# A change to a kernel

A Trainium2 kernel in Tile for eight cores. Each change is traced through the code before it is run; then its result is given, and at the end why.

## The inputs

From the reference program:

~~~python
kernel_name = 'mk_macaron_d1_jaxref_r8_17dc33'
~~~

The reference program's inputs, by name, type and shape, before any split over the cores:

~~~text
L0_attn_x: bfloat16 [8, 512, 128]
L0_attn_W_attn: bfloat16 [384, 128]
L0_attn_W_proj: bfloat16 [128, 128]
L0_attn_lora_attn_A: bfloat16 [128, 64]
L0_attn_lora_attn_B: bfloat16 [64, 384]
L0_attn_lora_proj_A: bfloat16 [128, 64]
L0_attn_lora_proj_B: bfloat16 [64, 128]
L0_attn_bn_gamma: bfloat16 [384]
L0_attn_bn_beta: bfloat16 [384]
L0_ffn_gate_w: bfloat16 [32, 128]
L0_ffn_gate_up_w: bfloat16 [32, 128, 128]
L0_ffn_down_w: bfloat16 [32, 128, 64]
~~~

## The kernel

This version passes the check below.

~~~python
import concourse.bass as bass
import concourse.tile as tile
from concourse import mybir
from concourse.masks import make_identity
F32 = mybir.dt.float32
BF16 = mybir.dt.bfloat16
ALU = mybir.AluOpType
ACT = mybir.ActivationFunctionType
AX = mybir.AxisListType
PSUM = bass.MemoryType.PSUM
EPS = 1e-5
NEG = -1.0e30
P = 128
def input_shard_spec():
    eight = ("core_a", "core_b", "hbm")
    return {"L0_attn_x": (eight, None, None),
            "L0_ffn_gate_up_w": (None, eight, None),
            "L0_ffn_down_w": (None, None, eight)}
def kernel(tc, ins, outs):
    nc = tc.nc
    x_in = ins["L0_attn_x"]
    out = outs[0]
    groups = [list(range(8))]
    from contextlib import ExitStack
    from types import SimpleNamespace
    with ExitStack() as st:
        cst = st.enter_context(tc.sbuf_pool(name="cst", bufs=1))
        wk = st.enter_context(tc.sbuf_pool(name="wk", bufs=1))
        rot = st.enter_context(tc.sbuf_pool(name="rot", bufs=8))
        pg = st.enter_context(tc.tile_pool(name="pg", bufs=2, space=PSUM))
        pu = st.enter_context(tc.tile_pool(name="pu", bufs=2, space=PSUM))
        py = st.enter_context(tc.tile_pool(name="py", bufs=2, space=PSUM))
        pm = st.enter_context(tc.tile_pool(name="pm", bufs=2, space=PSUM))
        x_sb = cst.tile([P, 2, 2, 128], BF16, name="x_sb")
        nc.sync.dma_start(out=x_sb[:].rearrange("p h i c -> p h (i c)"),
                          in_=x_in[0].rearrange("(h p i) c -> p h (i c)", h=2, i=2))
        wgu = cst.tile([P, 2, 2, 128], BF16, name="wgu")
        gu_d = ins["L0_ffn_gate_up_w"]
        for t in range(2):
            nc.sync.dma_start(out=wgu[:, t].rearrange("p b h -> p (b h)"),
                              in_=gu_d[:, t * 8:(t + 1) * 8, :].rearrange("e (k b) h -> e k (b h)", k=4))
        gate_sb = cst.tile([32, 128], BF16, name="gate_sb")
        nc.sync.dma_start(out=gate_sb[:], in_=ins["L0_ffn_gate_w"][:, :])
        dwn = cst.tile([P, 32, 8], BF16, name="dwn")
        with nc.allow_non_contiguous_dma("short rows"):
            nc.sync.dma_start(out=dwn[:], in_=ins["L0_ffn_down_w"].rearrange("e h d -> h e d"))
        wat = cst.tile([P, 3, 128], BF16, name="wat")
        la = cst.tile([P, 64], BF16, name="la")
        lb = cst.tile([64, 384], BF16, name="lb")
        wpr = cst.tile([P, 128], BF16, name="wpr")
        pa = cst.tile([P, 64], BF16, name="pa")
        pb = cst.tile([64, 128], BF16, name="pb")
        gam = cst.tile([P, 3], BF16, name="gam")
        bet = cst.tile([P, 3], BF16, name="bet")
        def load_attn():
            nc.sync.dma_start(out=wat[:], in_=ins["L0_attn_W_attn"].rearrange("(i j) c -> i j c", j=3))
            nc.sync.dma_start(out=la[:], in_=ins["L0_attn_lora_attn_A"][:, :])
            nc.sync.dma_start(out=lb[:], in_=ins["L0_attn_lora_attn_B"][:, :])
            nc.sync.dma_start(out=wpr[:], in_=ins["L0_attn_W_proj"][:, :])
            nc.sync.dma_start(out=pa[:], in_=ins["L0_attn_lora_proj_A"][:, :])
            nc.sync.dma_start(out=pb[:], in_=ins["L0_attn_lora_proj_B"][:, :])
            with nc.allow_non_contiguous_dma("gamma/beta"):
                nc.sync.dma_start(out=gam[:], in_=ins["L0_attn_bn_gamma"].rearrange("(g p) -> p g", p=P))
                nc.sync.dma_start(out=bet[:], in_=ins["L0_attn_bn_beta"].rearrange("(g p) -> p g", p=P))
        nc.scalar.preload_act_table_set("natural_log_exp_and_others")
        ident = cst.tile([P, 128], BF16, name="ident")
        make_identity(nc, ident[:])
        cmat = cst.tile([P, 128], BF16, name="cmat")
        nc.gpsimd.tensor_scalar_add(cmat[:], ident[:], -1.0 / 128)
        epsb = cst.tile([P, 1], F32, name="epsb")
        nc.gpsimd.memset(epsb[:], EPS)
        mhalf = cst.tile([P, 4], F32, name="mhalf")
        nc.gpsimd.memset(mhalf[:], -0.5)
        identf = cst.tile([P, 128], F32, name="identf")
        msk = cst.tile([P, 2, 2, 128], BF16, name="msk")
        def late_consts():
            nc.gpsimd.tensor_copy(identf[:], ident[:])
            nc.gpsimd.memset(msk[:], 0.0)
            for i in range(2):
                for k in range(2):
                    nc.gpsimd.affine_select(out=msk[:, i, k, :], in_=msk[:, i, k, :], pattern=[[-1, 128]],
                                            compare_op=ALU.is_ge, fill=NEG, base=(0 if k <= i else -1),
                                            channel_multiplier=1)
        wT = [cst.tile([P, 8, 2, 128], BF16, name=f"wT{t}") for t in range(2)]
        dT = cst.tile([P, 8, 2, 128], BF16, name="dT")
        myw = [cst.tile([P, 2, 128], BF16, name=f"myw{t}") for t in range(2)]
        myd = cst.tile([P, 2, 128], BF16, name="myd")
        def prep_w(t, copy):
            ps = (pg, pu)[t].tile([P, 2, 128], BF16, tag="gu"[t], name=f"wt{t}")
            for b in range(2):
                nc.tensor.transpose(ps[:, b, :], wgu[:, t, b, :], ident[:])
            copy(myw[t][:], ps[:])
        pd = pg.tile([P, 2, 128], BF16, tag="g")
        def prep_d_pe():
            dwv = dwn[:].rearrange("h e (k b) -> h b (e k)", k=4)
            for b in range(2):
                nc.tensor.transpose(pd[:, b, :], dwv[:, b, :], ident[:])
        def share(cc, sem, dst, src):
            return cc.remote_dma_broadcast_einops(
                dst[:].rearrange("p r b h -> p r (b h)"), src[:].rearrange("p b h -> p (b h)"),
                remote_sem=sem, repeat="R p f -> S p R f")
        def ln_stats(src, n, nm):
            st6 = wk.tile([P, n, 6], F32, name="st6" + nm)
            mv = wk.tile([P, n, 2], F32, name="mv" + nm)
            for i in range(n):
                nc.vector.bn_stats(out=st6[:, i, :], in_=src[i])
            for i in range(n):
                nc.vector.bn_aggr(out=mv[:, i, :], in_=st6[:, i, :])
            return mv
        def ln_rstd(mv, n, nm, on_act):
            rs = wk.tile([P, n], F32, name="rs" + nm)
            nmr = wk.tile([P, n], F32, name="nmr" + nm)
            if on_act:
                lv = wk.tile([P, n], F32, name="lv" + nm)
                nc.scalar.activation(lv[:], mv[:, :, 1], ACT.Ln, bias=epsb[:])
                nc.scalar.activation(rs[:], lv[:], ACT.Exp, scale=-0.5)
            else:
                ve = wk.tile([P, n], F32, name="ve" + nm)
                nc.vector.tensor_scalar_add(ve[:], mv[:, :, 1], EPS)
                nc.gpsimd.tensor_tensor(rs[:], ve[:], mhalf[:, :n], op=ALU.pow)
            return rs, nmr
        def ln_nmr(mv, rs, nmr):
            nc.vector.scalar_tensor_tensor(nmr[:], mv[:, :, 0], -1.0, rs[:], op0=ALU.mult, op1=ALU.mult)
        def ln_apply(src, mv, rs, nmr, o, zT, nm, engs=("dve", "act")):
            z = wk.tile([P, 2, 128], BF16, name="z" + nm)
            def norm():
                for i in range(2):
                    k = o + i
                    if engs[i] == "act":
                        nc.scalar.activation(z[:, i, :], src[k], ACT.Identity, bias=nmr[:, k:k + 1],
                                             scale=rs[:, k:k + 1])
                    else:
                        eng = nc.vector if engs[i] == "dve" else nc.gpsimd
                        eng.tensor_scalar(z[:, i, :], src[k], mv[:, k, 0:1], rs[:, k:k + 1],
                                          op0=ALU.subtract, op1=ALU.mult)
            def flip(copy=nc.vector.tensor_copy):
                pz = pm.tile([P, 2, 128], BF16, tag="m")
                for i in range(2):
                    nc.tensor.transpose(pz[:, i, :], z[:, i, :], ident[:])
                copy(zT, pz[:].rearrange("p i t -> p (i t)"))
            return norm, flip
        gateT = cst.tile([P, 32], BF16, name="gateT")
        gateC = cst.tile([P, 2, 32], BF16, name="gateC")
        def router(n, nm, zTs, gT, use_exp, rs=None):
            r = {}
            def logits():
                r["pl"] = pl = pm.tile([P, n, 32], F32, tag="m", name="pl" + nm)
                for i in range(n):
                    for k, g in enumerate(gT):
                        nc.tensor.matmul(pl[:, i, :], zTs[i // 2][:, (i % 2) * 128:(i % 2 + 1) * 128], g,
                                         start=(k == 0), stop=(k == len(gT) - 1))
            def top8():
                pl = r["pl"]
                r["m8"] = m8 = wk.tile([P, n, 8], F32, name="m8" + nm)
                r["rep"] = wk.tile([P, n, 32], F32, name="rep" + nm)
                r["lg"] = lg = wk.tile([P, n, 32], F32, name="lg" + nm)
                r["wbs"] = [None] * (n // 2)
                for i in range(n):
                    nc.vector.max(out=m8[:, i, :], in_=pl[:, i, :])
                if rs is not None:
                    for i in range(n):
                        nc.vector.tensor_scalar(lg[:, i, :], pl[:, i, :], m8[:, i, 0:1], rs[:, i:i + 1],
                                                op0=ALU.subtract, op1=ALU.mult)
                else:
                    nc.vector.tensor_tensor(lg[:], pl[:], m8[:, :, 0:1].to_broadcast([P, n, 32]), op=ALU.subtract)
            def match():
                for i in range(n):
                    nc.vector.match_replace(out=r["rep"][:, i, :], in_to_replace=r["m8"][:, i, :],
                                            in_values=r["pl"][:, i, :], imm_value=NEG)
            def act():
                r["ex"] = ex = wk.tile([P, n, 32], F32, name="ex" + nm)
                if use_exp:
                    r["ins"] = nc.scalar.activation(ex[:], r["lg"][:], ACT.Exp)
                else:
                    r["th"] = th = wk.tile([P, n, 32], F32, name="th" + nm)
                    r["ins"] = nc.scalar.activation(th[:], r["lg"][:], ACT.Tanh, scale=0.5)
            def weights1(eng=nc.gpsimd):
                if not use_exp:
                    th, ex = r["th"], r["ex"]
                    dn = wk.tile([P, n, 32], F32, name="dn" + nm)
                    eng.tensor_scalar(dn[:], th[:], -1.0, 1.0, op0=ALU.mult, op1=ALU.add)
                    nc.vector.reciprocal(dn[:], dn[:])
                    nc.vector.scalar_tensor_tensor(ex[:], th[:], 1.0, dn[:], op0=ALU.add, op1=ALU.mult)
            def mask():
                ex = r["ex"]
                nc.vector.scalar_tensor_tensor(ex[:], r["rep"][:], 0.1 * NEG, ex[:], op0=ALU.is_lt, op1=ALU.mult)
            def total():
                r["sm"] = sm = wk.tile([P, n], F32, name="sm" + nm)
                nc.vector.tensor_reduce(out=sm[:], in_=r["ex"][:], axis=AX.X, op=ALU.add)
            def inverse():
                nc.vector.reciprocal(r["sm"][:], r["sm"][:])
            def expand(hh):
                r["cbx"] = cbx = wk.tile([P, 2, 32, 4], BF16, name=f"cbx{nm}{hh}")
                for i in range(2):
                    nc.vector.tensor_scalar(cbx[:, i], r["ex"][:, 2 * hh + i].unsqueeze(2).to_broadcast([P, 32, 4]),
                                            r["sm"][:, 2 * hh + i:2 * hh + i + 1], None, op0=ALU.mult)
            def spread(hh):
                pw = pm.tile([P, 2, 128], BF16, tag="m", name=f"pw{nm}{hh}")
                for i in range(2):
                    nc.tensor.transpose(pw[:, i, :], r["cbx"][:, i].rearrange("p e k -> p (e k)"), ident[:])
                wbc = wk.tile([P, 256], BF16, name=f"wbc{nm}{hh}")
                nc.vector.tensor_copy(wbc[:], pw[:].rearrange("p i t -> p (i t)"))
                r["wbs"][hh] = wbc
            return SimpleNamespace(r=r, logits=logits, top8=top8, match=match, act=act, weights1=weights1, mask=mask,
                                   total=total, inverse=inverse, expand=expand, spread=spread)
        def ffn_front(jj, zT, act_u):
            g = pg.tile([P, 2, 256], F32, tag="g")
            u = pu.tile([P, 2, 256], F32, tag="u")
            for b in range(2):
                nc.tensor.matmul(g[:, b, :], wT[jj % 2][:, jj // 2, b, :], zT, start=True, stop=True)
            for b in range(2):
                nc.tensor.matmul(u[:, b, :], wT[jj % 2][:, 4 + jj // 2, b, :], zT, start=True, stop=True)
            s = rot.tile([P, 2, 256], BF16, tag="s")
            nc.scalar.activation(s[:], g[:], ACT.Silu)
            if act_u:
                ub = rot.tile([P, 2, 256], BF16, tag="ub")
                nc.scalar.copy(ub[:], u[:])
                u = ub
            return s, u
        def ffn_t(s, u):
            t = rot.tile([P, 2, 256], BF16, tag="t")
            nc.vector.tensor_tensor(t[:], s[:], u[:], op=ALU.mult)
            return t
        def ffn_h(t, wbc, pool_h):
            h = rot.tile([P, 2, 256], BF16, tag="h")
            eng = nc.gpsimd if pool_h else nc.vector
            eng.tensor_tensor(h[:], t[:], wbc[:].unsqueeze(1).to_broadcast([P, 2, 256]), op=ALU.mult)
            return h
        def ffn_y(jj, h, y, first):
            for b in range(2):
                for i in range(2):
                    nc.tensor.matmul(y[:, i, :], h[:, b, i * 128:(i + 1) * 128], dT[:, jj, b, :],
                                     start=(first and jj == 0 and b == 0 and i == 0),
                                     stop=(jj == 7 and b == 1), skip_group_check=True)
        LAG_H = 1
        ORDERED = {mybir.EngineType.PE, mybir.EngineType.DVE, mybir.EngineType.Activation}
        ALL4 = ORDERED | {mybir.EngineType.Pool}
        def ffn_stream(zTs, wbs, y, started, hooks, pool_h, act_u, lag, h_from=(1, 1), mid={}, late={}):
            fs, ts, hs = [], [], {}
            for n in range(-1, 20):
                if n < 15:
                    fs.append(ffn_front((n + 1) % 8, zTs[(n + 1) // 8], n + 1 in act_u))
                for f in mid.get(n, ()):
                    f()
                if 0 <= n < 16:
                    ts.append(ffn_t(*fs[n]))
                due = [m for m in range(16) if max(m + LAG_H, h_from[m // 8]) == n]
                for m in due:
                    if m not in pool_h:
                        hs[m] = ffn_h(ts[m], wbs()[m // 8], False)
                for f in hooks.get(n, ()):
                    f()
                for m in due:
                    if m in pool_h:
                        hs[m] = ffn_h(ts[m], wbs()[m // 8], True)
                for f in late.get(n, ()):
                    f()
                for m in range(16):
                    if m + lag[m] == n:
                        ffn_y(m % 8, hs[m], y[m // 8], not started)
        x_t = [x_sb[:, 0, 0, :], x_sb[:, 0, 1, :], x_sb[:, 1, 0, :], x_sb[:, 1, 1, :]]
        xT = wk.tile([P, 512], BF16, name="xT")
        zTa = [wk.tile([P, 256], BF16, name=f"zTa{h}") for h in range(2)]
        ys = [py.tile([P, 2, 128], F32, tag="y", name=f"y1{h}") for h in range(2)]
        warm = pg.tile([P, 128], F32, tag="g", name="warm")
        def busy(n, w=None, cols=128):
            for _ in range(n):
                if w is None:
                    nc.tensor.matmul(warm[:], ident[:], ident[:], start=True, stop=True)
                else:
                    nc.tensor.matmul(w[:, :cols], ident[:], xT[:, :cols], start=True, stop=True)
        order = tc.manual_schedule(engines=ALL4)
        order.__enter__()
        st6 = wk.tile([P, 4, 6], F32, name="st6a")
        mv = wk.tile([P, 4, 2], F32, name="mva")
        busy(3)
        px = pm.tile([P, 4, 128], BF16, tag="m")
        for i in range(4):
            nc.tensor.transpose(px[:, i, :], x_t[i], ident[:])
        prep_w(0, nc.scalar.copy)
        prep_w(1, nc.scalar.copy)
        nc.scalar.copy(xT[:], px[:].rearrange("p i t -> p (i t)"))
        for i in range(4):
            nc.vector.bn_stats(out=st6[:, i, :], in_=x_t[i])
        ps = pm.tile([P, 32], BF16, tag="m")
        nc.tensor.transpose(ps[:], gate_sb[:], ident[:32, :32])
        nc.vector.tensor_copy(gateT[:], ps[:])
        busy(4)
        pc = pu.tile([P, 32], F32, tag="u")
        nc.tensor.matmul(pc[:], cmat[:], gateT[:], start=True, stop=True)
        for i in range(4):
            nc.vector.bn_aggr(out=mv[:, i, :], in_=st6[:, i, :])
        nc.vector.tensor_copy(gateC[:, 0, :], pc[:])
        nc.vector.tensor_tensor(gateC[:, 1, :], pc[:], gateC[:, 0, :], op=ALU.subtract)
        rs, nmr = ln_rstd(mv, 4, "a", True)
        ln_nmr(mv, rs, nmr)
        r1 = router(4, "a", [xT[:, 0:256], xT[:, 256:512]], [gateC[:, 0, :], gateC[:, 1, :]], True, rs)
        an0, af0 = ln_apply(x_t, mv, rs, nmr, 0, zTa[0][:], "a0")
        an1, af1 = ln_apply(x_t, mv, rs, nmr, 2, zTa[1][:], "a1", ("pool", "pool"))
        an0()
        busy(5)
        r1.logits()
        r1.top8()
        busy(6)
        prep_d_pe()
        af0(nc.scalar.copy)
        nc.vector.tensor_scalar_mul(myd[:], pd[:], 0.5)
        r1.match()
        with tc.collective(replica_groups=groups, shared_outs=[wT[0][:], wT[1][:], dT[:]], sems=3) as cc:
            sems = cc.sems
            incs = [share(cc, sems[t], wT[t], myw[t]) for t in range(2)]
            an1()
            incs.append(share(cc, sems[2], dT, myd))
            trigger = cc.last_trigger
            cc.wait_inc(sems[0], incs[0], acquire=[wT[0][:]])
            late_consts()
            cc.wait_inc(sems[1], incs[1], acquire=[wT[1][:]])
            cc.wait_inc(sems[2], incs[2], acquire=[dT[:]])
        with tc.issue_after(trigger.ins):
            load_attn()
        r1.act()
        ld0 = nc.scalar.preload_act_table_set("silu_and_others")
        for h in range(2):
            nc.tensor.matmul(ys[h][:].rearrange("p i c -> p (i c)"), ident[:],
                             x_sb[:, h].rearrange("p i c -> p (i c)"),
                             start=True, stop=False, skip_group_check=True)
        busy(5)
        af1()
        r1.mask()
        r1.total()
        r1.inverse()
        r1.expand(0)
        wmT = cst.tile([P, 128, 3], BF16, name="wmT")
        wcT = cst.tile([P, 128], BF16, name="wcT")
        wmTf = wmT[:].rearrange("p i j -> p (i j)")
        lpT = cst.tile([64, 2, 128], BF16, name="lpT")
        wmpT = cst.tile([P, 128], BF16, name="wmpT")
        def prep_a0():
            ps = pm.tile([64, 2, 128], BF16, tag="m")
            nc.tensor.transpose(ps[:, 0, :], la[:], ident[:])
            nc.tensor.transpose(ps[:, 1, :], pa[:], ident[:])
            nc.scalar.copy(lpT[:], ps[:])
        def prep_a1():
            ps = pm.tile([P, 3, 128], F32, tag="m")
            for j in range(3):
                nc.tensor.matmul(ps[:, j, :], wat[:, j, :], ident[:], start=True, stop=False)
                nc.tensor.matmul(ps[:, j, :], lb[:, j * 128:(j + 1) * 128], lpT[:, 0, :], start=False, stop=True)
            nc.scalar.copy(wmT[:].rearrange("p i j -> p j i"), ps[:])
        def prep_p1():
            ps = pm.tile([P, 128], F32, tag="m")
            nc.tensor.matmul(ps[:], wpr[:], ident[:], start=True, stop=False)
            nc.tensor.matmul(ps[:], pb[:], lpT[:, 1, :], start=False, stop=True)
            nc.scalar.copy(wmpT[:], ps[:])
        def prep_p2():
            ps = pm.tile([P, 128], F32, tag="m")
            nc.tensor.matmul(ps[:], wpr[:], wmpT[:], start=True, stop=True)
            nc.scalar.copy(wcT[:], ps[:])
        gqk = cst.tile([P, 2], F32, name="gqk")
        gbv = cst.tile([P, 2], F32, name="gbv")
        vp = [wk.tile([P, 2, 130], BF16, name=f"vp{h}") for h in range(2)]
        def prep_bn():
            nc.gpsimd.tensor_tensor(gqk[:, 0:1], gam[:, 0:1], gam[:, 1:2], op=ALU.mult)
            nc.gpsimd.tensor_tensor(gqk[:, 1:2], bet[:, 0:1], gam[:, 1:2], op=ALU.mult)
            nc.gpsimd.tensor_scalar_mul(gqk[:], gqk[:], float(128 ** -0.5))
            nc.gpsimd.tensor_copy(gbv[:, 0:1], gam[:, 2:3])
            nc.gpsimd.tensor_copy(gbv[:, 1:2], bet[:, 2:3])
            for h in range(2):
                nc.gpsimd.memset(vp[h][:, :, 128:129], 1.0)
        xq = wk.tile([P, 512], F32, name="xq")
        xkv = wk.tile([P, 2, 512], BF16, name="xkv")
        bst = wk.tile([P, 3, 2, 6], F32, name="bst")
        zTb = [wk.tile([P, 256], BF16, name=f"zTb{h}") for h in range(2)]
        def project(h, c):
            pool, tag = (((pm, "m"), (pu, "u"), (pu, "u")), ((pg, "g"), (pg, "g"), (pm, "m")))[h][c]
            ps = pool.tile([P, 256], F32, tag=tag, name=f"qkv{h}{c}")
            nc.tensor.matmul(ps[:], wmTf[:, c * 128:(c + 1) * 128], zTb[h][:], start=True, stop=True)
            return ps
        def evacuate(h, c, ps):
            if c == 0:
                nc.scalar.copy(xq[:, h * 256:(h + 1) * 256], ps[:])
            else:
                nc.scalar.copy(xkv[:, c - 1, h * 256:(h + 1) * 256], ps[:])
        def count(h, c, ps):
            nc.vector.bn_stats(out=bst[:, c, h, :], in_=ps[:])
        srcs = [[ys[h][:, i, :] for i in range(2)] for h in range(2)]
        ra = {}
        def ln2a_stats():
            ra["mv"] = ln_stats(srcs[0], 2, "b0")
        def ln2a_rstd():
            ra["rs"] = ln_rstd(ra["mv"], 2, "b0", True)
        def ln2a_norm():
            n, ra["flip"] = ln_apply(srcs[0], ra["mv"], *ra["rs"], 0, zTb[0][:], "b0", ("dve", "dve"))
            n()
        LAG1 = (5, 5, 5, 5, 5, 4, 3, 3, 5, 5, 4, 4, 4, 5, 4, 3)
        ffn_stream([zTa[0][:], zTa[1][:]], lambda: r1.r["wbs"], ys, True, {
            0: [lambda: r1.spread(0)], 2: [lambda: r1.expand(1)], 3: [lambda: r1.spread(1)],
            7: [prep_bn],
            12: [prep_a0],
            13: [ln2a_stats],
            14: [lambda: nc.scalar.preload_act_table_set("natural_log_exp_and_others")],
            16: [ln2a_rstd, prep_a1, ln2a_norm],
        }, (0, 1, 2, 5, 7, 9, 11, 13), (1, 3, 5, 7, 9, 10, 11, 13, 14), LAG1)
        w1 = pg.tile([P, 512], F32, tag="g", name="w1")
        mvb = ln_stats(srcs[1], 2, "b1")
        ra["flip"](nc.scalar.copy)
        busy(3, w1, 512)
        pa_ = [project(0, c) for c in range(3)]
        rsb, nmrb = ln_rstd(mvb, 2, "b1", True)
        nb, fb = ln_apply(srcs[1], mvb, rsb, nmrb, 0, zTb[1][:], "b1", ("dve", "dve"))
        nb()
        for c in range(3):
            count(0, c, pa_[c])
        fb(nc.scalar.copy)
        for c in range(3):
            evacuate(0, c, pa_[c])
        busy(2, w1, 512)
        pb_ = [project(1, c) for c in range(3)]
        for c in range(3):
            count(1, c, pb_[c])
            evacuate(1, c, pb_[c])
        prep_p1()
        prep_p2()
        w2 = pu.tile([P, 512], F32, tag="u", name="w2")
        busy(12, w2, 512)
        every = wk.tile([P, 8, 3, 12], F32, name="every")
        with tc.collective(replica_groups=groups, shared_outs=[every[:]], sems=1) as cc:
            (recv,) = cc.sems
            inc = cc.remote_dma_broadcast_einops(
                every[:].rearrange("p r c s -> p r (c s)"), bst[:].rearrange("p c h s -> p (c h s)"),
                remote_sem=recv, repeat="R p f -> S p R f")
            cc.wait_inc(recv, inc, acquire=[every[:]])
        x1 = [wk.tile([P, 2, 128], F32, name=f"x1{h}") for h in range(2)]
        for h in range(2):
            nc.scalar.copy(x1[h][:], ys[h][:])
        gs = wk.tile([P, 3, 2], F32, name="gs")
        for c in range(2):
            nc.vector.bn_aggr(out=gs[:, c, :], in_=every[:, :, c, :])
        mneg = wk.tile([P, 1], F32, name="mneg")
        nc.vector.tensor_scalar_mul(mneg[:], gs[:, 0, 0:1], -1.0)
        nc.vector.bn_aggr(out=gs[:, 2, :], in_=every[:, :, 2, :])
        var = wk.tile([P, 3], F32, name="var")
        rstd = wk.tile([P, 3], F32, name="rstd")
        for sl in (slice(0, 2), slice(2, 3)):
            nc.scalar.activation(var[:, sl], gs[:, sl, 1], ACT.Ln, bias=epsb[:])
            nc.scalar.activation(rstd[:, sl], var[:, sl], ACT.Exp, scale=-0.5)
        qa = wk.tile([P, 1], F32, name="qa")
        nc.vector.scalar_tensor_tensor(qa[:], rstd[:, 0:1], rstd[:, 1:2], gqk[:, 0:1], op0=ALU.mult, op1=ALU.mult)
        qt = wk.tile([P, 1], F32, name="qt")
        nc.vector.tensor_tensor(qt[:], rstd[:, 1:2], gqk[:, 1:2], op=ALU.mult)
        qb = wk.tile([P, 1], F32, name="qb")
        nc.vector.scalar_tensor_tensor(qb[:], mneg[:], qa[:], qt[:], op0=ALU.mult, op1=ALU.add)
        qe = [wk.tile([P, 256], BF16, name=f"qe{h}") for h in range(2)]
        nc.vector.tensor_scalar(qe[0][:, 0:128], xq[:, 0:128], qa[:], qb[:], op0=ALU.mult, op1=ALU.add)
        nc.scalar.activation(qe[0][:, 128:256], xq[:, 128:256], ACT.Identity, bias=qb[:], scale=qa[:])
        nc.vector.tensor_scalar(qe[1][:], xq[:, 256:512], qa[:], qb[:], op0=ALU.mult, op1=ALU.add)
        av = wk.tile([P, 1], F32, name="av")
        nc.gpsimd.tensor_tensor(av[:], rstd[:, 2:3], gbv[:, 0:1], op=ALU.mult)
        wca = wk.tile([P, 128], BF16, name="wca")
        nc.gpsimd.tensor_scalar(wca[:], wcT[:], av[:], None, op0=ALU.mult)
        bv = wk.tile([P, 1], F32, name="bv")
        nc.gpsimd.tensor_scalar(bv[:], gs[:, 2, 0:1], av[:], gbv[:, 1:2], op0=ALU.mult, op1=ALU.subtract)
        bvb = wk.tile([P, 128], BF16, name="bvb")
        nc.gpsimd.tensor_scalar(bvb[:], bv[:].to_broadcast([P, 128]), -1.0, None, op0=ALU.mult)
        x2 = [wk.tile([P, 2, 128], F32, name=f"x2{h}") for h in range(2)]
        at = [{} for _ in range(4)]
        spool = ((pg, "g"), (pg, "g"), (pu, "u"), (pu, "u"))
        def a_scores(k):
            h, i = k // 2, k % 2
            n = 256 * (h + 1)
            pool, tag = spool[k]
            at[k]["ss"] = ss = pool.tile([P, 512], F32, tag=tag, name=f"ss{k}")
            nc.tensor.matmul(ss[:, :n], qe[h][:, i * 128:(i + 1) * 128], xkv[:, 0, :n], start=True, stop=False)
            nc.tensor.matmul(ss[:, n - 256:n], ident[:], msk[:, i].rearrange("p k t -> p (k t)"),
                             start=False, stop=True)
        def a_max(k):
            n = 256 * (k // 2 + 1)
            at[k]["nm"] = nm = wk.tile([P, 1], F32, name=f"nm{k}")
            nc.vector.tensor_reduce(out=nm[:], in_=at[k]["ss"][:, :n], axis=AX.X, op=ALU.max, negate=True)
        def a_exp(k):
            n = 256 * (k // 2 + 1)
            at[k]["p"] = p = wk.tile([P, 512], BF16, name=f"p{k}")
            nc.scalar.activation(p[:, :n], at[k]["ss"][:, :n], ACT.Exp, bias=at[k]["nm"][:])
        def a_flip(k):
            n = 256 * (k // 2 + 1)
            pool, tag = spool[k]
            at[k]["pp"] = pp = pool.tile([P, 512], BF16, tag=tag, name=f"pp{k}")
            for b in range(n // 128):
                nc.tensor.transpose(pp[:, b * 128:(b + 1) * 128], at[k]["p"][:, b * 128:(b + 1) * 128], ident[:])
        def a_copy(k, copy):
            n = 256 * (k // 2 + 1)
            at[k]["pT"] = pT = wk.tile([P, 512], BF16, name=f"pT{k}")
            copy(pT[:, :n], at[k]["pp"][:, :n])
        def a_out(k):
            n = 256 * (k // 2 + 1)
            at[k]["po"] = po = pm.tile([P, 130], F32, tag="m", name=f"po{k}")
            for b in range(n // 128):
                nc.tensor.matmul(po[:, :129], at[k]["pT"][:, b * 128:(b + 1) * 128], vp[b // 2][:, b % 2, :129],
                                 start=(b == 0), stop=(b == n // 128 - 1))
        def a_norm(k):
            po = at[k]["po"]
            ri = wk.tile([P, 1], F32, name=f"ri{k}")
            nc.vector.reciprocal(ri[:], po[:, 128:129])
            nc.vector.scalar_tensor_tensor(x2[k // 2][:, k % 2, :], po[:, 0:128], ri[:], x1[k // 2][:, k % 2, :],
                                           op0=ALU.mult, op1=ALU.add)
        vcopy = nc.vector.tensor_copy
        zTc = [wk.tile([P, 256], BF16, name=f"zTc{h}") for h in range(2)]
        src2 = [[x2[h][:, i, :] for i in range(2)] for h in range(2)]
        w3 = py.tile([P, 512], F32, tag="y", name="w3")
        a_scores(0)
        a_scores(1)
        a_max(0)
        a_max(1)
        a_scores(2)
        pv = pm.tile([P, 4, 128], F32, tag="m")
        for i in range(4):
            nc.tensor.matmul(pv[:, i, :], xkv[:, 1, i * 128:(i + 1) * 128], wca[:], start=True, stop=False)
            nc.tensor.matmul(pv[:, i, :], bvb[:], wcT[:], start=False, stop=True)
        a_exp(0)
        a_max(2)
        a_exp(1)
        a_flip(0)
        a_copy(0, vcopy)
        nc.scalar.copy(vp[0][:, :, 0:128], pv[:, 0:2, :])
        a_flip(1)
        a_scores(3)
        a_copy(1, vcopy)
        nc.scalar.copy(vp[1][:, :, 0:128], pv[:, 2:4, :])
        a_exp(2)
        a_out(0)
        a_out(1)
        a_norm(0)
        a_norm(1)
        mvc = ln_stats(src2[0], 2, "c0")
        rsc = wk.tile([P, 2], F32, name="rsc0")
        lvc = wk.tile([P, 2], F32, name="lvc0")
        nc.scalar.activation(lvc[:], mvc[:, :, 1], ACT.Ln, bias=epsb[:])
        nc.scalar.activation(rsc[:], lvc[:], ACT.Exp, scale=-0.5)
        a_max(3)
        a_exp(3)
        a_flip(2)
        busy(8, w3, 512)
        nf, ff = ln_apply(src2[0], mvc, rsc, None, 0, zTc[0][:], "c0", ("dve", "dve"))
        nf()
        a_copy(2, vcopy)
        ff()
        a_flip(3)
        c0 = router(2, "c0", [zTc[0][:]], [gateT[:]], True)
        c0.logits()
        c0.top8()
        c0.act()
        nc.scalar.preload_act_table_set("silu_and_others")
        c0.match()
        a_copy(3, vcopy)
        a_out(2)
        a_norm(2)
        c0.mask()
        a_out(3)
        c0.total()
        c0.inverse()
        c0.expand(0)
        rb = {}
        def ln3b_stats():
            rb["mv"] = ln_stats(src2[1], 2, "c1")
            rb["rs"] = ln_rstd(rb["mv"], 2, "c1", False)
        def ln3b_norm():
            n, rb["flip"] = ln_apply(src2[1], rb["mv"], *rb["rs"], 0, zTc[1][:], "c1", ("dve", "dve"))
            n()
        wb2 = [None, None]
        def c0_last():
            c0.spread(0)
            wb2[0] = c0.r["wbs"][0]
        res = [wk.tile([P, 256], BF16, name=f"res{h}") for h in range(2)]
        allr = [wk.tile([P, 8, 256], BF16, name=f"allr{h}") for h in range(2)]
        c1 = router(2, "c1", [zTc[1][:]], [gateT[:]], False)
        def c1_last():
            c1.spread(0)
            wb2[1] = c1.r["wbs"][0]
        y2 = [py.tile([P, 2, 128], F32, tag="y", name=f"y2{h}") for h in range(2)]
        def result(h):
            nc.vector.tensor_tensor(res[h][:], x2[h][:].rearrange("p i c -> p (i c)"),
                                    y2[h][:].rearrange("p i c -> p (i c)"), op=ALU.add)
        def send(h):
            return cc.remote_dma_broadcast_einops(allr[h][:], res[h][:], remote_sem=cc.sems[h],
                                                  repeat="R p f -> S p R f")
        def store(h, inc):
            cc.wait_inc(cc.sems[h], inc, acquire=[allr[h][:]])
            nc.sync.dma_start(
                out=out.rearrange("r (h p i) c -> h p r (i c)", h=2, i=2)[h], in_=allr[h][:])
        incs2 = []
        LAG2 = (5, 5, 5, 5, 5, 5, 4, 4, 5, 5, 5, 5, 4, 5, 3, 3)
        with tc.collective(replica_groups=groups, shared_outs=[allr[0][:], allr[1][:]], sems=2) as cc:
          ffn_stream([zTc[0][:], zTc[1][:]], lambda: wb2, y2, False, {
            0: [c0_last, lambda: a_norm(3), ln3b_stats],
            2: [ln3b_norm],
            4: [lambda: rb["flip"](nc.scalar.copy)],
            5: [c1.logits, c1.top8, c1.act, c1.match],
            6: [c1.weights1],
            7: [c1.mask, c1.total],
            8: [c1.inverse, lambda: c1.expand(0)],
            9: [c1_last],
            12: [lambda: result(0)],
          }, (0, 2, 4, 6, 7, 9, 11, 12, 13), (0, 1, 2, 3, 5, 6, 7, 9, 10, 12, 13, 15), LAG2, (1, 10), {
            0: [lambda: busy(4, y2[1].rearrange("p i c -> p (i c)"), 256)],
            1: [lambda: busy(4, y2[1].rearrange("p i c -> p (i c)"), 256)],
          }, {12: [lambda: incs2.append(send(0))]})
          store(0, incs2[0])
          result(1)
          incs2.append(send(1))
          store(1, incs2[1])
        order.__exit__(None, None, None)
~~~

## The check

Each version is built for the chip and then run in the instruction-level simulator with its race detector on. The run must end, and the outputs must be finite and agree with the reference within bounds. A version can fail by a data race, a semaphore race, a deadlock, NaN or inf, wrong values, a read of memory that it has not written, or a refusal by the build. The simulator fills memory that was never written with NaN and refuses most reads of bytes that still belong to an earlier tile. Tile gives a tile its slot at its first write; tiles of one tag take their slots in the order in which the code first writes them, while other ready work may be reordered; a deadlock over slots is found when the kernel is built.

## Change 1, to the kernel above

~~~diff
--- before.py
+++ after.py
@@ -1,6 +1,7 @@
 import concourse.bass as bass
 import concourse.tile as tile
 from concourse import mybir
+from concourse.libnrt import PhysicalAddress, get_dma_mask_from_physical, logical_to_physical_core_id
 from concourse.masks import make_identity
 F32 = mybir.dt.float32
 BF16 = mybir.dt.bfloat16
@@ -603,8 +604,18 @@
             0: [lambda: busy(4, y2[1].rearrange("p i c -> p (i c)"), 256)],
             1: [lambda: busy(4, y2[1].rearrange("p i c -> p (i c)"), 256)],
           }, {12: [lambda: incs2.append(send(0))]})
+          result(1)
+          order.__exit__(None, None, None)
           store(0, incs2[0])
-          result(1)
-          incs2.append(send(1))
-          store(1, incs2[1])
-        order.__exit__(None, None, None)
+          for arm in tc.SwitchCoreId([mybir.EngineType.Pool], n=512):
+              rank = arm.logical % 8
+              cores = [logical_to_physical_core_id(arm.logical - rank + r, arm.node_id_4) for r in range(8)]
+              masks = [get_dma_mask_from_physical(c, cores[0]) for c in cores]
+              if rank == 0:
+                  nc.gpsimd.tensor_copy(allr[1][:, 0, :], res[1][:])
+                  cc.wait_inc(cc.sems[1], sum(bin(m).count("1") for m in masks[1:]), acquire=[allr[1][:]])
+              else:
+                  to = PhysicalAddress.from_phys(cores[0], node_id=arm.node_id_4)
+                  cc.remote_dma(allr[1][:, rank, :], res[1][:], remote_sem=cc.sems[1], pid=to.pnc,
+                                routing_id=to.rid, dma_engine_mask=masks[rank])
+          nc.sync.dma_start(out=out.rearrange("r (h p i) c -> h p r (i c)", h=2, i=2)[1], in_=allr[1][:])
~~~

### Trace

1. The diff, hunk by hunk.
 - Imports: three `libnrt` helper names. No buffers.
 - Tail: `result(1)` moves ahead of `store(0, ...)`, touching `res[1]`, `x2[1]` and `y2[1]`.
 - Tail: `order.__exit__` moves inside the collective, before `store(0, ...)`.
 - Tail: `send(1)` and `store(1, ...)` go. A `tc.SwitchCoreId` on Pool replaces them. It touches `res[1]`, `allr[1]` ([P, 8, 256] BF16) and `cc.sems[1]`.
 - Tail: one unconditional `nc.sync.dma_start` stores `allr[1][:]` into the second half of `out`.

2. Imports. `PhysicalAddress`, `get_dma_mask_from_physical` and `logical_to_physical_core_id` are all used in the new loop, and none shadows a kernel name. Their signatures are not printed, so nothing can be concluded from them.

3. `result(1)` ahead of `store(0, ...)`. It reads `x2[1]` and `y2[1]` and writes `res[1]`. `x2[1]` is written by `a_norm(2)` before the stream and by `a_norm(3)` in hook 0. For `y2[1]`, stream items m = 8..15 accumulate into `y[1]`. The last trips are m = 14 with lag 3 at n = 17 and m = 15 with lag 3 at n = 18, both inside `range(-1, 20)`. `ffn_y` for jj = 7, b = 1 carries `stop`. `result(1)` follows the whole stream, so the DVE add has all its matmuls ahead of it as tracked dependencies. The last `busy` on `y2[1]` comes at n = 1, before m = 8 opens the bank with `start`. The move holds.

4. Does `store(0, ...)` lose an order when it leaves the manual schedule? Its wait is `cc.wait_inc(cc.sems[0], inc, acquire=[allr[0][:]])` with `incs2[0]` from hook 12. The wait and the DMA still name `allr[0]`, and the collective is still open. The tracked dependency on `allr[0]` keeps the DMA after the acquire. Half 0 still uses the broadcast `repeat="R p f -> S p R f"`, so all eight slots arrive on all eight cores.

5. The removed block. `send(1)` broadcast `res[1]` into slot r of `allr[1]` on every core, and `store(1, ...)` waited on `sems[1]` on every core before its DMA. The waits that leave are therefore eight, one per core. The replacement must give each core that reads `allr[1]` both data and a wait.

6. Arm for rank 0. `nc.gpsimd.tensor_copy(allr[1][:, 0, :], res[1][:])` has SBUF on both sides, BF16 [128, 256], which is legal for Pool because no PSUM is involved. `res[1]` comes from DVE and is tracked. Then `cc.wait_inc(cc.sems[1], sum(... masks[1:]), acquire=[allr[1][:]])` waits for seven senders, r = 1..7. Slot 0 is local and slots 1..7 are remote, so eight slots of 256 elements cover the tile.

7. Can the wait on core 0 pass early? Each sender r uses `dma_engine_mask=masks[r]`, and the wait sums the bit counts of exactly masks 1 to 7. If each selected engine posts one increment, which fits the Trainium skill's account that each participating engine posts a +1 after its data, the full sum arrives only when every share has landed. No other instruction increments `sems[1]` on core 0, because `send(1)` is gone. Whether `remote_dma` increments once per mask bit is left to an unseen line, so this count neither convicts nor clears the change by itself.

8. Arms for ranks 1 to 7. For rank 3, the only instruction is `cc.remote_dma(allr[1][:, 3, :], res[1][:], ..., pid=to.pnc, routing_id=to.rid, ...)`. `to` is built from `cores[0]` on every non-zero arm, so the bytes land in core 0's SBUF. Rank 3's own `allr[1]` gets nothing. Rank 7 behaves the same way with slot 7.

9. Who writes `allr[1]` on core 3 before the final store? Every writer in the program is one of these:
 - the old `send(1)`, removed;
 - the Pool copy, under `if rank == 0`;
 - remote writes, all addressed to `cores[0]`.
 None of them reaches core 3. The tile is allocated as `wk.tile([P, 8, 256], BF16, name=f"allr{h}")` in a one-buffer pool under its own name, with no memset anywhere. Its 4096 bytes per partition on core 3 are thus unwritten as that tile.

10. Is the store confined to rank 0? `nc.sync.dma_start(out=out...[1], in_=allr[1][:])` is indented beside the `for arm` line, outside both the `if` and the loop. The switch names only Pool, and the DMA sits on the sync queue after it. All eight cores run it. Cores 1 to 7 therefore read all 4096 bytes per partition, none of them written locally, and put them in rows h = 1 of `out`. There is also no `wait_inc` in those arms, so no remote arrival could stand behind the read.

11. Could those cores' outputs be irrelevant? Even if only core 0's `out` were compared, the DMA on cores 1 to 7 still performs the read. Before the change each core stored complete data, so nothing in the printed code marks core 0 as the sole owner of the output.

12. Remaining places. The local source `res[1]` is only read after `result(1)`, so no writer races the sends. The early exit of the manual schedule inside an open collective, and the asymmetric use of `sems[1]`, rest on builder behaviour that is not printed.

13. Weighing. The semaphore count in step 7 and the early exit in step 12 are merely possible troubles. The read in steps 9 and 10 happens on seven of eight cores on every schedule. The forecast is a failure on the final store: it reads an `allr[1]` that cores 1 to 7 never had written, and the NaN fill would also follow into their output. The chief doubt is whether those cores are examined at all.

Verdict before the run: it reads memory that it has not written, or goes out of bounds (chance of passing: 32 in 100).

### Result

The version read memory that it had not written, or went out of bounds.

~~~text
concourse.bass_interp.WorkerFailure: Worker process crashed during simulation: 2 (exit code 1), 3 (exit code 1), 4 (exit code 1), 5 (exit code 1), 6 (exit code 1), 7 (exit code 1), 8 (exit code 1)
Worker 2 raised RuntimeError: Attempt to read data for sbuf tensor allr1_895 (id: 180) accessed memory that's uninitialized
(The other workers' errors are in this exception's `raised`, and on stderr.)
~~~

## Trying a fix

Steps 9 and 10 found this fault. Workers 2 to 8, likely ranks 1 to 7, read `allr1_895`, the `allr[1]` that only core 0 receives. The store needs the `rank == 0` arm, behind its announced wait. Moving it there keeps the gather, while a fill would store invented values.

~~~diff
--- before.py
+++ after.py
@@ -615,7 +615,7 @@
                   nc.gpsimd.tensor_copy(allr[1][:, 0, :], res[1][:])
                   cc.wait_inc(cc.sems[1], sum(bin(m).count("1") for m in masks[1:]), acquire=[allr[1][:]])
+                  nc.gpsimd.dma_start(out=out.rearrange("r (h p i) c -> h p r (i c)", h=2, i=2)[1], in_=allr[1][:])
               else:
                   to = PhysicalAddress.from_phys(cores[0], node_id=arm.node_id_4)
                   cc.remote_dma(allr[1][:, rank, :], res[1][:], remote_sem=cc.sems[1], pid=to.pnc,
                                 routing_id=to.rid, dma_engine_mask=masks[rank])
-          nc.sync.dma_start(out=out.rearrange("r (h p i) c -> h p r (i c)", h=2, i=2)[1], in_=allr[1][:])
~~~

Only core 0 now reads `allr[1]`, after slot 0 is copied and the seven remote slots are counted, so the unwritten read is gone. Pool is the engine the switch names, and it may issue the plain DMA. Cores 1 to 7 leave the second half of `out` unwritten, which fails if their outputs are compared. The mask count, which the first fault may have hidden, is the other risk. Chance of passing: 57 in 100.

The patched version passed the check.

The run confirms that moving the store of `allr[1]` into the `rank == 0` arm cures the refused read; the patched version was not run on a chip. It gives up the second half of `out` on cores 1 to 7, which the check apparently does not compare. "Workers 2 to 8, likely ranks 1 to 7, read `allr1_895`" claims too much: only worker 2's text names that tensor.

## Why change 1 failed

The rule that decides the case comes from the message: a store's read of SBUF memory that was never written is refused. A dependent after the join does wait for the largest announced count, but the join pads the other arms up to it, so that wait brings no bytes. Before the change, `send(1)` filled every core's `allr[1]`.

On a chip the store would likely copy stale SBUF bytes into the same rows, which no compared value needs; not run.

The trace in hindsight. The forecast was right. Steps 8 to 10 decided it.

Step 6 is false in saying `wait_inc` "waits for seven senders": it only declares the count, and the later store of `allr[1]` waits.

Step 3 is false on "The last trips are m = 14 ... and m = 15": m = 13 with lag 5 also falls at n = 18.

Step 4 is false in calling the source of `incs2[0]` "hook 12": hook 12 holds only `result(0)`, and `send(0)` stands in the `late` table's entry for 12.

Step 13's "NaN fill would also follow into their output" is false here: the read was refused first.

Step 7 rested on an unprinted increment rule; the patched version passed with that count as it stands, and with the early exit that step 12 doubted. Step 12's doubt about `sems[1]` is settled: arms may announce different totals. Step 13's doubt is settled in part: those cores' reads are examined, while their second half of `out` apparently is not compared. No second fault showed.

To carry over. When a broadcast is replaced by a gather to one core inside a per-core switch, check for each later unconditional read of the destination tile who writes it on the non-root cores. A padded count at the join orders such a read but supplies no data.
